# A change to a kernel

A Trainium2 kernel in Tile for eight cores. Each change is traced through the code before it is run; then its result is given, and at the end why.

## The inputs

From the reference program:

~~~python
kernel_name = 'mk_seq_preln_d1_jaxref_r8_865fb7'
~~~

The reference program's inputs, by name, type and shape, before any split over the cores:

~~~text
L0_attn_hidden_states: bfloat16 [8, 256, 256]
L0_attn_wq: bfloat16 [2048, 256]
L0_attn_wk: bfloat16 [512, 256]
L0_attn_wv: bfloat16 [512, 256]
L0_attn_wo: bfloat16 [256, 2048]
L0_attn_wq_s: bfloat16 [2048, 256]
L0_attn_wk_s: bfloat16 [512, 256]
L0_attn_wv_s: bfloat16 [512, 256]
L0_attn_wo_s: bfloat16 [256, 2048]
L0_ffn_gate_kernel: bfloat16 [256, 8]
L0_ffn_w0_kernel: bfloat16 [8, 256, 512]
L0_ffn_w1_kernel: bfloat16 [8, 256, 512]
L0_ffn_wo_kernel: bfloat16 [8, 512, 256]
~~~

## The kernel

This version passes the check below.

~~~python
import numpy as np
import ml_dtypes
from concourse import bass, mybir
from concourse.libnrt import PhysicalAddress, get_dma_mask_from_physical, logical_to_physical_core_id
F32 = mybir.dt.float32
BF = mybir.dt.bfloat16
AF = mybir.ActivationFunctionType
ALU = mybir.AluOpType
MESH = ("core_a", "core_b", "hbm")
SLOTS = 64
def input_shard_spec():
    return {"L0_attn_hidden_states": (MESH, None, None)}
def _consts():
    inv = 1.0 / 500000.0 ** (np.arange(0, 64, 2, dtype=np.float64) / 64)
    ang = np.arange(256, dtype=np.float64)[None, :] * inv[:, None]
    cos = np.tile(np.cos(ang), (4, 1))
    sin = np.tile(np.sin(ang), (4, 1))
    mask = np.where(np.arange(128)[:, None] > np.arange(128)[None, :], -1e30, 0.0)
    tri = np.triu(np.ones((128, 128)))
    slot = np.tile(np.arange(1, SLOTS + 1, dtype=np.float64), (128, 1))
    cap = np.where(tri > 0, 3e38, 0.0)
    return np.concatenate([cos, cos, -sin, sin, np.eye(128), mask, mask, mask, mask, tri, slot, cap], axis=1).astype(ml_dtypes.bfloat16)
def _address(arm, rank):
    logical = arm.logical - arm.logical % 8 + rank
    return PhysicalAddress.from_phys(logical_to_physical_core_id(logical, arm.node_id_4) % 128, node_id=arm.node_id_4)
def kernel(tc, ins, outs):
    nc = tc.nc
    x_d = ins["L0_attn_hidden_states"]
    out_d = outs[0]
    cst_d = nc.inline_tensor(_consts(), name="rope_ident")
    groups = [list(range(8))]
    from contextlib import ExitStack
    with ExitStack() as ctx:
        cp = ctx.enter_context(tc.sbuf_pool(name="cp", bufs=1))
        wp = ctx.enter_context(tc.sbuf_pool(name="wp", bufs=1))
        sm = ctx.enter_context(tc.sbuf_pool(name="sm", bufs=2))
        x_sb = cp.tile([128, 2, 256], BF, name="x_sb")
        nc.sync.dma_start(out=x_sb[:], in_=x_d[0].rearrange("(q p) c -> p q c", p=128))
        idt = cp.tile([128, 640], BF, name="idt")
        nc.scalar.dma_start(out=idt[:], in_=cst_d[:, 1024:1664])
        ident = idt[:, 0:128]
        cst = cp.tile([128, 1024], BF, name="cst")
        coscos = cst[:, 0:512].rearrange("p (a b) -> p a b", a=2)
        sinsin = cst[:, 512:1024].rearrange("p (a b) -> p a b", a=2)
        nc.scalar.preload_act_table(AF.Exp)
        wk_n = wp.tile([128, 4, 256], BF, name="wk_n")
        wq_n = [wp.tile([128, 4, 256], BF, name=f"wq_n{b}") for b in range(2)]
        wq_v = ins["L0_attn_wq"][:, :].rearrange("(n b p) c -> n p b c", p=128, n=4)
        nc.scalar.dma_start(out=wk_n[:], in_=ins["L0_attn_wk"][:, :].rearrange("(b p) c -> p b c", p=128))
        for b in range(2):
            nc.scalar.dma_start(out=wq_n[b][:], in_=wq_v[b])
        nc.scalar.dma_start(out=cst[:], in_=cst_d[:, 0:1024])
        dsp = cp.tile([128, 256 + SLOTS], BF, name="dsp")
        nc.scalar.dma_start(out=dsp[:], in_=cst_d[:, 1664:1920 + SLOTS])
        wq_p = wp.tile([128, 2048], BF, name="wq_p")
        wq_g = ins["L0_attn_wq"][1024:2048, :].rearrange("(i jh d) c -> i d jh c", i=4, d=32)
        for i in range(4):
            nc.sync.dma_start(out=wq_p[32 * i:32 * i + 32, :].rearrange("p (a c) -> p a c", c=256), in_=wq_g[i])
        gk = cp.tile([128, 2, 8], BF, name="gk")
        nc.sync.dma_start(out=gk[:], in_=ins["L0_ffn_gate_kernel"][:, :].rearrange("(k p) e -> p k e", p=128))
        wqT = wp.tile([128, 2, 1024], BF, name="wqT")
        wqT1 = wp.tile([128, 16, 128], BF, name="wqT1")
        wvT = wp.tile([128, 2, 512], BF, name="wvT")
        woT = wp.tile([128, 16, 256], BF, name="woT")
        nc.sync.dma_start_transpose(out=wvT[:], in_=ins["L0_attn_wv"][:, :])
        nc.sync.dma_start_transpose(out=wqT1[:], in_=wq_p[:])
        nc.sync.dma_start_transpose(out=woT[:], in_=ins["L0_attn_wo"][:, :])
        w0, w1, wo = [], [], []
        for e in range(8):
            for lst, nm, k in ((w0, "w0", 2), (w1, "w1", 2), (wo, "wo", 4)):
                t = wp.tile([128, k, 1024 // k], BF, name=f"{nm}_{e}")
                nc.sync.dma_start(out=t[:], in_=ins[f"L0_ffn_{nm}_kernel"][e].rearrange("(k p) m -> p k m", p=128))
                lst.append(t)
        nhalf = cp.tile([128, 1], F32, name="nhalf")
        nc.gpsimd.memset(nhalf[:], -0.5)
        v_sb = cp.tile([128, 2, 8, 65], BF, name="v_sb")
        nc.gpsimd.memset(v_sb[:, :, :, 64:65], 1.0)
        def stats(src, q):
            st = sm.tile([128, 6], F32, name="st", tag="st", bufs=4)
            nc.vector.bn_stats(out=st[:], in_=src[:, q, :])
            return spread_of(st)
        def spread_of(st):
            mv = sm.tile([128, 2], F32, name="mv", tag="mv", bufs=4)
            rs = sm.tile([128, 1], F32, name="rs", tag="rs", bufs=4)
            nc.vector.bn_aggr(out=mv[:], in_=st[:])
            nc.vector.tensor_scalar(out=rs[:], in0=mv[:, 1:2], scalar1=1e-5, scalar2=None, op0=ALU.add)
            nc.gpsimd.tensor_tensor(out=rs[:], in0=rs[:], in1=nhalf[:], op=ALU.pow)
            return mv, rs
        def scale(dst, src, q, mv, rs):
            return nc.vector.tensor_scalar(out=dst[:, q, :], in0=src[:, q, :], scalar1=mv[:, 0:1], scalar2=rs[:, 0:1],
                                           op0=ALU.subtract, op1=ALU.mult)
        xn = cp.tile([128, 2, 256], BF, name="xn")
        for q in range(2):
            xn_ins = scale(xn, x_sb, q, *stats(x_sb, q))
        xnT = cp.tile([128, 2, 256], BF, name="xnT")
        wkT = wp.tile([128, 2, 1024 // 2], BF, name="wkT")
        kR = cp.tile([128, 2, 2, 256], BF, name="kR")
        qR = cp.tile([128, 8, 2, 256], BF, name="qR")
        o_sb = cp.tile([128, 2, 2048], BF, name="o_sb")
        oT = cp.tile([128, 2, 16, 128], BF, name="oT")
        x1 = cp.tile([128, 2, 256], F32, name="x1")
        rl_all = cp.tile([128, 16, 4, 1], F32, name="rl_all")
        ones = cp.tile([128, 1], BF, name="ones")
        nc.vector.memset(ones[:], 1.0)
        with tc.psum_pool(name="psA", bufs=2, reuse_waits="tile") as ps, tc.manual_schedule(engines={mybir.EngineType.PE, mybir.EngineType.Pool}):
            turn = [0]
            def mtile(dt, shape):
                if turn[0] is not None:
                    turn[0] += 1
                    if turn[0] % 2 == 0:
                        return ps.tile(shape, dt, name="ma", tag="a%d" % (turn[0] // 2 % 2), bufs=1)
                return ps.tile(shape, dt, name="m", tag="m", bufs=2)
            def w_transpose(src):
                m = mtile(BF, [128, 2, 512])
                for cc in range(2):
                    for b in range(4):
                        nc.tensor.transpose(m[:, cc, b * 128:(b + 1) * 128], src[:, b, cc * 128:(cc + 1) * 128], ident)
                return m
            def x_transpose():
                m = mtile(BF, [128, 2, 256])
                for q in range(2):
                    for cc in range(2):
                        nc.tensor.transpose(m[:, cc, q * 128:(q + 1) * 128], xn[:, q, cc * 128:(cc + 1) * 128], ident)
                nc.vector.tensor_copy(out=xnT[:], in_=m[:])
            rope_n = [0]
            def rope(m, dst):
                raw = sm.tile([128, 2, 256], BF, name="raw", tag="raw", bufs=4)
                t1 = sm.tile([128, 2, 256], BF, name="t1", tag="t1", bufs=4)
                t2 = sm.tile([128, 2, 256], BF, name="t2", tag="t2", bufs=4)
                nc.scalar.copy(out=raw[:], in_=m[:])
                nc.vector.tensor_tensor(out=t1[:], in0=raw[:], in1=coscos, op=ALU.mult)
                nc.vector.tensor_tensor(out=t2[:], in0=raw[:, ::-1, :], in1=sinsin, op=ALU.mult)
                rope_n[0] += 1
                eng = nc.gpsimd if 4 <= rope_n[0] <= 8 else nc.vector
                eng.tensor_tensor(out=dst, in0=t1[:], in1=t2[:], op=ALU.add)
            def proj(stat):
                m = mtile(F32, [128, 2, 256])
                for h in range(2):
                    for cc in range(2):
                        nc.tensor.matmul(m[:, h, :], lhsT=stat(h, cc), rhs=xnT[:, cc, :],
                                         start=cc == 0, stop=cc == 1)
                return m
            def wk_block():
                m = w_transpose(wk_n)
                for cc in range(2):
                    for G in range(2):
                        nc.scalar.copy(
                            out=wkT[:, cc, G * 256:(G + 1) * 256].rearrange("p (h i d) -> p i h d", h=2, i=4),
                            in_=m[:, cc, G * 256:(G + 1) * 256].rearrange("p (i h d) -> p i h d", i=4, h=2))
            def wq_block(b):
                m = w_transpose(wq_n[b])
                for cc in range(2):
                    dst = wqT[:, cc, :].rearrange("p (jh i d) -> p i jh d", jh=8, i=4)[:, 2 * b:2 * b + 2]
                    src = m[:, cc, :].rearrange("p (i jh d) -> p i jh d", i=2, jh=8)
                    if cc == 0:
                        nc.scalar.copy(out=dst, in_=src)
                    else:
                        nc.vector.tensor_copy(out=dst, in_=src)
            def q_tile(t):
                def stat(h, cc):
                    if t < 4:
                        c0 = t * 256 + h * 128
                        return wqT[:, cc, c0:c0 + 128]
                    return wqT1[:, (t - 4) * 4 + h * 2 + cc, :]
                rope(proj(stat), qR[:, t])
            def k_tile(G):
                rope(proj(lambda h, cc: wkT[:, cc, G * 256 + h * 128:G * 256 + h * 128 + 128]), kR[:, G])
            def v_proj(kt):
                m = mtile(F32, [128, 512])
                for cc in range(2):
                    nc.tensor.matmul(m[:], lhsT=xnT[:, cc, kt * 128:(kt + 1) * 128], rhs=wvT[:, cc, :],
                                     start=cc == 0, stop=cc == 1)
                nc.scalar.copy(out=v_sb[:, kt, :, 0:64], in_=m[:].rearrange("p (g d) -> p g d", g=8))
            def scores_of(u):
                G, cols = u
                n = len(cols) * 128
                whole = len(cols) < 4
                diag = [c for c, (t, qt, kt) in enumerate(cols) if qt == kt]
                on_pe = whole
                runs = [(0, 4)] if len(diag) == 4 else [(c, 1) for c in diag]
                P = sm.tile([128, 4, 512], BF, name="P", tag="P", bufs=3)
                for heads in ((range(4),) if whole else (range(2), range(2, 4))):
                    sp = {i // 2: ps.tile([128, 2, 512], F32, name="s", tag="s", bufs=2) for i in heads[::2]}
                    c = 0
                    while c < len(cols):
                        t, qt, kt = cols[c]
                        w = 2 if cols[c + 1:c + 2] == [(t, qt + 1, kt)] else 1
                        for h in range(2):
                            for i in heads:
                                r = slice(32 * i, 32 * i + 32)
                                nc.tensor.matmul(sp[i // 2][:, i % 2, c * 128:(c + w) * 128],
                                                 lhsT=kR[r, G, h, kt * 128:(kt + 1) * 128],
                                                 rhs=qR[r, t, h, qt * 128:(qt + w) * 128],
                                                 start=h == 0 and c == 0, stop=not on_pe and h == 1 and c + w == len(cols))
                        c += w
                    for i in heads if on_pe else ():
                        for c, w in runs:
                            nc.tensor.matmul(sp[i // 2][:, i % 2, c * 128:(c + w) * 128], lhsT=ident,
                                             rhs=idt[:, 128:128 + w * 128], start=False, stop=c == runs[-1][0])
                    for pr, s in sp.items():
                        last_exp[0] = nc.scalar.activation(out=P[:, 2 * pr:2 * pr + 2, 0:n], in_=s[:, :, 0:n],
                                                           func=AF.Exp, scale=0.125)
                        if not on_pe:
                            yield
                            d = 4 // len(diag)
                            v = P[:, 2 * pr:2 * pr + 2, :].rearrange("p i (b k) -> p i b k", b=4)[:, :, diag[0]::d, :]
                            nc.vector.tensor_tensor(out=v, in0=v, in1=dsp[:, 128 + SLOTS:256 + SLOTS].unsqueeze(1).unsqueeze(1)
                                                    .broadcast_to([128, 2, len(diag), 128]), op=ALU.min)
                    yield u, P
            def scores(u):
                return list(scores_of(u))[-1]
            def half(s):
                return next(s)
            def attend(uP, only=None):
                (G, cols), P = uP
                os = []
                for t, qt in sorted({(t, qt) for t, qt, kt in cols if only is None or t in only}):
                    o = mtile(F32, [128, 4, 65])
                    for i in range(4):
                        for kt in range(qt + 1):
                            c = cols.index((t, qt, kt)) * 128
                            nc.tensor.matmul(o[:, i, :], lhsT=P[:, i, c:c + 128], rhs=v_sb[:, kt, 4 * G + i, :],
                                             start=kt == 0, stop=kt == qt)
                    os.append((t, qt, o))
                for t, qt, o in os:
                    nc.vector.reciprocal(out=rl_all[:, t * 2 + qt], in_=o[:, :, 64:65])
                for t, qt, o in os:
                    nc.vector.tensor_tensor(out=o_sb[:, qt, :].rearrange("p (g j d) -> p j g d", g=8, j=4)[:, t % 4, 4 * G:4 * G + 4, :],
                                            in0=o[:, :, 0:64], in1=rl_all[:, t * 2 + qt].broadcast_to([128, 4, 64]), op=ALU.mult)
            def chunks(G, jp):
                return [(4 * G + i) * 2 + jp for i in range(4)]
            def o_transpose(G, pairs, dve=False):
                m = mtile(BF, [128, 8, 128])
                for x, (jp, qt) in enumerate(pairs):
                    for k, n in enumerate(chunks(G, jp)):
                        nc.tensor.transpose(m[:, x * 4 + k, :], o_sb[:, qt, n * 128:(n + 1) * 128], ident)
                for x, (jp, qt) in enumerate(pairs):
                    dst = oT[:, qt].rearrange("p (g jp) k -> p jp g k", jp=2)[:, jp, 4 * G:4 * G + 4, :]
                    (nc.scalar.copy if x and not dve else nc.vector.tensor_copy)(out=dst, in_=m[:, x * 4:x * 4 + 4])
            proj_out = {}
            def proj_chunks(qt, G, jps):
                if 2 not in proj_out:
                    proj_out[2] = ps.tile([128, 2, 512], F32, name="po", tag="s", bufs=2)
                    for q in range(2):
                        proj_out[q] = proj_out[2][:, q, 0:256]
                for n in (n for jp in jps for n in chunks(G, jp)):
                    nc.tensor.matmul(proj_out[qt], lhsT=oT[:, qt, n, :], rhs=woT[:, n, :], start=n == 0, stop=n == 15)
            gc = cp.tile([128, 2, 2, 8], BF, name="gc")
            def gate_terms():
                m = mtile(F32, [128, 8])
                for cc in range(2):
                    nc.tensor.matmul(m[:], lhsT=mean_w[:], rhs=gk[:, cc, :], start=cc == 0, stop=cc == 1)
                gf = sm.tile([128, 2, 8], F32, name="gf")
                nc.vector.tensor_tensor(out=gf[:], in0=gk[:], in1=m[:].unsqueeze(1).broadcast_to([128, 2, 8]), op=ALU.subtract)
                nc.vector.tensor_copy(out=gc[:, 0], in_=gf[:])
                nc.vector.tensor_tensor(out=gc[:, 1], in0=gf[:], in1=gc[:, 0], op=ALU.subtract)
            def residual(qt):
                for dst in (xa, x1):
                    nc.vector.tensor_tensor(out=dst[:, qt, :], in0=proj_out[qt], in1=x_sb[:, qt, :], op=ALU.add)
                nc.vector.tensor_tensor(out=xb[:, qt, :], in0=x1[:, qt, :], in1=xa[:, qt, :], op=ALU.subtract)
            def normalize(q, st=None):
                mv, rs = spread_of(st) if st else stats(x1, q)
                if st:
                    return mv, rs
                nc.gpsimd.tensor_scalar(out=xh[:, q, :], in0=x1[:, q, :], scalar1=mv[:, 0:1], scalar2=rs[:, 0:1],
                                        op0=ALU.subtract, op1=ALU.mult)
                return rs
            def moments(q):
                st = sm.tile([128, 6], F32, name="st", tag="st", bufs=4)
                nc.vector.bn_stats(out=st[:], in_=x1[:, q, :])
                return st
            def normalize_act(q, mv, rs):
                nb = sm.tile([128, 1], F32, name="nb")
                nc.vector.tensor_scalar(out=nb[:], in0=mv[:, 0:1], scalar1=rs[:, 0:1], scalar2=-1.0, op0=ALU.mult, op1=ALU.mult)
                nc.scalar.activation(out=xh[:, q, :], in_=x1[:, q, :], func=AF.Identity, scale=rs[:, 0:1], bias=nb[:, 0:1])
            def transposed(src, dst, q):
                m = mtile(BF, [128, 2, 128])
                for cc in range(2):
                    nc.tensor.transpose(m[:, cc, :], src[:, q, cc * 128:(cc + 1) * 128], ident)
                nc.scalar.copy(out=dst[:, q], in_=m[:])
            def spin(n):
                for k in range(n):
                    nc.tensor.matmul(warm[:, k % 2, :], lhsT=junk[:, 0:128], rhs=junk[:], start=True, stop=True)
            def logits(q):
                m = mtile(F32, [128, 8])
                terms = [(xaT, 0), (xaT, 1), (xbT, 0)]
                for n, (src, g) in enumerate(terms):
                    for cc in range(2):
                        nc.tensor.matmul(m[:], lhsT=src[:, q, cc, :], rhs=gc[:, g, cc, :], start=n == cc == 0, stop=n == 2 and cc == 1)
                return m
            def top2(m):
                top = sm.tile([128, 8], F32, name="top")
                nc.vector.max(out=top[:], in_=m[:])
                return top
            def select(q, m, top):
                nc.vector.tensor_scalar(out=sel[:, q, :], in0=m[:], scalar1=top[:, 1:2], scalar2=None, op0=ALU.is_ge)
            def keep(m):
                lg = sm.tile([128, 8], F32, name="lg")
                nc.scalar.copy(out=lg[:], in_=m[:])
                return lg
            th = cp.tile([128, 2, 2], F32, name="th")
            def lead(q, top, rs):
                nc.vector.tensor_scalar(out=th[:, q, 0:1], in0=top[:, 0:1], scalar1=top[:, 1:2], scalar2=rs[:, 0:1],
                                        op0=ALU.subtract, op1=ALU.mult)
                nc.scalar.activation(out=th[:, q, 0:1], in_=th[:, q, 0:1], func=AF.Tanh, scale=0.5)
            def weights(args, gathered=True):
                c1 = sm.tile([128, 2, 8], F32, name="c1")
                for q, lg, top in args:
                    nc.vector.tensor_scalar(out=th[:, q, 1:2], in0=th[:, q, 0:1], scalar1=-0.5, scalar2=0.5, op0=ALU.mult, op1=ALU.add)
                    nc.vector.tensor_scalar(out=c1[:, q, :], in0=lg[:], scalar1=top[:, 0:1], scalar2=th[:, q, 0:1],
                                            op0=ALU.is_equal, op1=ALU.mult)
                for q, lg, top in args:
                    nc.vector.tensor_scalar(out=comb[:, q, :], in0=lg[:], scalar1=top[:, 1:2], scalar2=th[:, q, 1:2],
                                            op0=ALU.is_ge, op1=ALU.mult)
                for q, lg, top in args:
                    nc.vector.tensor_tensor(out=comb[:, q, :], in0=comb[:, q, :], in1=c1[:, q, :], op=ALU.add)
                    if gathered:
                        nc.gpsimd.tensor_tensor(
                            out=Wm[:, q].rearrange("p (a b) k -> p a b k", b=2),
                            in0=Pm[:, q].rearrange("p (a b) k -> p a b k", b=2),
                            in1=pairs(comb[:, q, :], q).unsqueeze(3).broadcast_to([128, 4, 2, SLOTS]), op=ALU.mult)
            def pairs(v, q):
                v = v.rearrange("p (a b) -> p a b", b=2)
                return v[:, :, ::-1] if q else v
            def count(q):
                m = mtile(F32, [128, 8])
                nc.tensor.matmul(m[:], lhsT=dsp[:, 0:128], rhs=sel[:, q, :], start=True, stop=True)
                return m
            def number(q, m):
                nc.vector.tensor_tensor(out=pos[:, q, :], in0=m[:], in1=sel[:, q, :], op=ALU.mult)
            def place(q):
                nc.vector.tensor_tensor(
                    out=Pm[:, q].rearrange("p (a b) k -> p a b k", b=2),
                    in0=dsp[:, 128:128 + SLOTS].unsqueeze(1).unsqueeze(1).broadcast_to([128, 4, 2, SLOTS]),
                    in1=pairs(pos[:, q, :], q).unsqueeze(3).broadcast_to([128, 4, 2, SLOTS]), op=ALU.is_equal)
            def gather(q):
                m = [mtile(F32, [128, 4, 2, SLOTS]) if q else ps.tile([128, 4, 2, SLOTS], F32, name="g0", tag="s", bufs=2)
                     for _ in range(2)]
                for cc in range(2):
                    nc.tensor.matmul(m[cc][:, :, :, :].rearrange("p a b k -> p (a b k)"), lhsT=xh[:, q, cc * 128:(cc + 1) * 128],
                                     rhs=Pm[:, q].rearrange("p e k -> p (e k)"), start=True, stop=True)
                return m
            def gathered(q, m):
                for a in range(0, 4, 2 if q else 4):
                    b = a + 2 if q else 4
                    for cc in range(2):
                        dst = xg[:, cc].rearrange("p (a b) s k -> p a (b s) k", b=2)
                        dst = dst[:, :, 2:0:-1, :] if q else dst[:, :, 0::3, :]
                        (nc.vector.tensor_copy if cc else nc.scalar.copy)(out=dst[:, a:b], in_=m[cc][:, a:b])
            def unplace(q):
                m = mtile(BF, [128, 4, 128])
                for a in range(4):
                    nc.tensor.transpose(m[:, a, :], Wm[:, q, 2 * a:2 * a + 2, :].rearrange("p b k -> p (b k)"), ident)
                nc.vector.tensor_copy(out=WT[:, q], in_=m[:, 0:3])
                for b in range(2):
                    r = slice(b * 64, b * 64 + 64)
                    nc.vector.tensor_copy(out=WL[r, q, b ^ q, :], in_=m[r, 3, :])
            def up(q, e):
                return q, e, act(up_cols(htile(), e, lambda cc: xhT[:, q, cc, :], 0, 128))
            def htile():
                return ps.tile([128, 2, 512], F32, name="h", tag="s", bufs=2)
            def up_cols(h, e, rhs, c0, c1):
                for n, w_ in enumerate((w0, w1)):
                    for mc in range(4):
                        for cc in range(2):
                            nc.tensor.matmul(h[:, n, mc * 128 + c0:mc * 128 + c1], lhsT=w_[e][:, cc, mc * 128:(mc + 1) * 128],
                                             rhs=rhs(cc), start=cc == 0, stop=cc == 1)
                return h
            def slots(e, s0, s1):
                return lambda cc: xg[:, cc, e, s0:s1].rearrange("p s k -> p (s k)")
            def act(h, parts=1):
                sl = sm.tile([128, 512], BF, name="sl", tag="sl", bufs=3)
                it = sm.tile([128, 4, 128], BF, name="it", tag="it", bufs=3)
                nc.scalar.activation(out=sl[:], in_=h[:, 0, :], func=AF.Silu)
                w = 512 // parts
                for c in range(0, 512, w):
                    nc.vector.tensor_tensor(out=it[:].rearrange("p a b -> p (a b)")[:, c:c + w], in0=h[:, 1, c:c + w], in1=sl[:, c:c + w],
                                            op=ALU.mult)
                return it
            def up_half(e, q):
                b = (e & 1) ^ q
                h = early[e] if e in early else early.setdefault(e, htile())
                up_cols(h, e, slots(e, b, b + 1), b * 64, b * 64 + 64)
            def up_g(e):
                if e in early:
                    up_half(e, 1)
                    return e, act(early[e])
                return e, act(up_cols(htile(), e, slots(e, 0, 2), 0, 128), 2 if e == 7 else 1)
            pair_y = {}
            def down_g(e, it):
                y = mtile(F32, [128, 256])
                for k in range(4):
                    nc.tensor.matmul(y[:], lhsT=it[:, k, :], rhs=wo[e][:, k, :], start=k == 0, stop=k == 3)
                a, b = divmod(e, 2)
                if b == 0 or a == 3:
                    pair_y[e if a == 3 else a] = [sm.tile([128, 256], BF, name="ys", tag="ys", bufs=6) for _ in range(1 if a == 3 else 2)]
                if a == 3:
                    nc.scalar.copy(out=pair_y[e][0][:], in_=y[:])
                else:
                    nc.scalar.copy(out=pair_y[a][b][0:64, :], in_=y[0:64, :])
                    nc.scalar.copy(out=pair_y[a][1 - b][64:128, :], in_=y[64:128, :])
            def spread(acc, a):
                for q in range(2):
                    nc.tensor.matmul(acc[q][:], lhsT=WT[:, q, a, :] if a < 3 else WL[:, q, a - 6, :],
                                     rhs=pair_y[a][q if a < 3 else 0][:], start=False, stop=a == 7)
            def down(q, e, it):
                y = mtile(F32, [128, 256])
                for k in range(4):
                    nc.tensor.matmul(y[:], lhsT=it[:, k, :], rhs=wo[e][:, k, :], start=k == 0, stop=k == 3)
                nc.vector.scalar_tensor_tensor(out=(ob if e == 7 else x2)[:, q, :], in0=y[:], scalar=comb[:, q, e:e + 1],
                                               in1=(x2 if e else x1)[:, q, :], op0=ALU.mult, op1=ALU.add)
            def checks():
                nc.vector.tensor_reduce(out=lim[:, 2:3], in_=pos[:], axis=mybir.AxisListType.XY, op=ALU.max)
                nc.vector.tensor_scalar(out=bad[:, 2:3], in0=lim[:, 2:3], scalar1=float(SLOTS), scalar2=None, op0=ALU.is_gt)
                nc.vector.tensor_tensor(out=bad[:, 1:2], in0=bad[:, 0:1], in1=bad[:, 2:3], op=ALU.add)
            def checks_sum():
                m = mtile(F32, [1, 2])
                nc.tensor.matmul(m[:], lhsT=ones[:], rhs=bad[:, 0:2], start=True, stop=True)
                nc.vector.tensor_copy(out=cnt[:], in_=m[:])
            def check_rows():
                flat = rl_all[:].rearrange("p a b c -> p (a b c)")
                nc.vector.tensor_reduce(out=lim[:, 0:1], in_=flat, axis=mybir.AxisListType.X, op=ALU.min)
                nc.vector.tensor_reduce(out=lim[:, 1:2], in_=flat, axis=mybir.AxisListType.X, op=ALU.max)
                nc.vector.tensor_scalar(out=bad[:, 2:3], in0=lim[:, 0:1], scalar1=1e-30, scalar2=None, op0=ALU.is_lt)
                nc.vector.tensor_scalar(out=bad[:, 1:2], in0=lim[:, 1:2], scalar1=1e30, scalar2=None, op0=ALU.is_gt)
                nc.vector.tensor_tensor(out=bad[:, 0:1], in0=bad[:, 2:3], in1=bad[:, 1:2], op=ALU.add)
            def safe_attention():
                for t in range(8):
                    G = t // 4
                    for i in range(4):
                        r = slice(32 * i, 32 * i + 32)
                        c0 = ((4 * G + i) * 4 + t % 4) * 64
                        for qt in range(2):
                            nk = (qt + 1) * 128
                            S = mtile(F32, [128, 256])
                            for h in range(2):
                                nc.tensor.matmul(S[:, 0:nk], lhsT=qR[r, t, h, qt * 128:(qt + 1) * 128], rhs=kR[r, G, h, 0:nk],
                                                 start=h == 0, stop=False)
                            nc.tensor.matmul(S[:, qt * 128:nk], lhsT=idt[:, 128:256], rhs=ident, start=False, stop=True)
                            mx = sm.tile([128, 2], F32, name="mx")
                            nc.vector.tensor_reduce(out=mx[:, 0:1], in_=S[:, 0:nk], axis=mybir.AxisListType.X, op=ALU.max)
                            nc.vector.tensor_scalar(out=mx[:, 1:2], in0=mx[:, 0:1], scalar1=-0.125, scalar2=None, op0=ALU.mult)
                            Ps = sm.tile([128, 2, 128], BF, name="Ps")
                            nc.scalar.activation(out=Ps[:, 0:qt + 1, :].rearrange("p a b -> p (a b)"), in_=S[:, 0:nk], func=AF.Exp,
                                                 bias=mx[:, 1:2], scale=0.125)
                            pm = mtile(BF, [128, 2, 128])
                            pT = sm.tile([128, 2, 128], BF, name="pT")
                            for kt in range(qt + 1):
                                nc.tensor.transpose(pm[:, kt, :], Ps[:, kt, :], ident)
                            nc.vector.tensor_copy(out=pT[:, 0:qt + 1, :], in_=pm[:, 0:qt + 1, :])
                            o = mtile(F32, [128, 65])
                            for kt in range(qt + 1):
                                nc.tensor.matmul(o[:], lhsT=pT[:, kt, :], rhs=v_sb[:, kt, 4 * G + i, :], start=kt == 0, stop=kt == qt)
                            nc.vector.reciprocal(out=mx[:, 0:1], in_=o[:, 64:65])
                            nc.vector.tensor_scalar(out=o_sb[:, qt, c0:c0 + 64], in0=o[:, 0:64], scalar1=mx[:, 0:1], scalar2=None,
                                                    op0=ALU.mult)
                for qt in range(2):
                    for G in range(2):
                        o_transpose(G, [(0, qt), (1, qt)])
                    proj_out.clear()
                    proj_chunks(qt, 0, (0, 1))
                    proj_chunks(qt, 1, (0, 1))
                    residual(qt)
                    rs = normalize(qt)
                    transposed(xa, xaT, qt)
                    transposed(xb, xbT, qt)
                    m = logits(qt)
                    top = top2(m)
                    lead(qt, top, rs)
                    weights([(qt, keep(m), top)], False)
            def dense_moe():
                for qt in range(2):
                    transposed(xh, xhT, qt)
                    for e in range(8):
                        down(*up(qt, e))
            last_exp = [None]
            U = [(0, [(t, 0, 0), (t, 1, 0), (t, 1, 1)]) for t in range(4)]
            U.append((1, [(t, 0, 0) for t in range(4, 8)]))
            U += [(1, [(t, 1, kt) for t in (a, a + 1) for kt in range(2)]) for a in (4, 6)]
            xh = cp.tile([128, 2, 256], BF, name="xh")
            xhT = cp.tile([128, 2, 2, 128], BF, name="xhT")
            xaT = cp.tile([128, 2, 2, 128], BF, name="xaT")
            xbT = cp.tile([128, 2, 2, 128], BF, name="xbT")
            mean_w = cp.tile([128, 128], BF, name="mean_w")
            nc.gpsimd.memset(mean_w[:], 1.0 / 256)
            comb = cp.tile([128, 2, 8], F32, name="comb")
            lim = cp.tile([128, 3], F32, name="lim")
            bad = cp.tile([128, 4], BF, name="bad")
            cnt = cp.tile([1, 2], mybir.dt.int32, name="cnt")
            x2 = cp.tile([128, 2, 256], F32, name="x2")
            sel = cp.tile([128, 2, 8], BF, name="sel")
            pos = cp.tile([128, 2, 8], BF, name="pos")
            Pm = cp.tile([128, 2, 8, SLOTS], BF, name="Pm")
            Wm = cp.tile([128, 2, 8, SLOTS], BF, name="Wm")
            xg = cp.tile([128, 2, 8, 2, SLOTS], BF, name="xg")
            WT = cp.tile([128, 2, 3, 128], BF, name="WT")
            WL = cp.tile([128, 2, 2, 128], BF, name="WL")
            xa = cp.tile([128, 2, 256], BF, name="xa")
            xb = cp.tile([128, 2, 256], BF, name="xb")
            ob = cp.tile([128, 2, 256], BF, name="ob")
            every = [cp.tile([128, 7, 256], BF, name=f"every{q}") for q in range(2)]
            junk = cp.tile([128, 512], BF, name="junk")
            nc.vector.memset(junk[:], 0.0)
            jp = ps.tile([128, 2, 512], F32, name="jp", tag="s", bufs=2)
            for n in range(9):
                nc.tensor.matmul(jp[:, n % 2, :], lhsT=junk[:, 0:128], rhs=junk[:], start=True, stop=True)
            with tc.issue_after(xn_ins.ins):
                wk_block()
            x_transpose()
            wq_block(0)
            wq_block(1)
            k_tile(0)
            q_tile(0)
            q_tile(1)
            v_proj(0)
            v_proj(1)
            q_tile(2)
            p0 = scores(U[0])
            q_tile(3)
            p1 = scores(U[1])
            attend(p0)
            k_tile(1)
            q_tile(4)
            p2 = scores(U[2])
            attend(p1)
            q_tile(5)
            q_tile(6)
            q_tile(7)
            p3 = scores(U[3])
            attend(p2)
            gate_terms()
            ET = mybir.EngineType
            early = {}
            with tc.manual_schedule(engines={ET.PE, ET.Pool, ET.DVE, ET.Activation}):
                if True:
                    s4, s5, s6 = [scores_of(u) for u in U[4:]]
                    half(s5)
                    half(s5)
                    half(s5)
                    o_transpose(0, [(0, 0), (0, 1)], True)
                    attend(p3)
                    half(s4)
                    p5 = half(s5)
                    half(s4)
                    half(s4)
                    o_transpose(0, [(1, 0), (1, 1)], True)
                    attend(p5)
                    half(s6)
                    p4 = half(s4)
                    half(s6)
                    attend(p4, (4, 5))
                    half(s6)
                    proj_chunks(0, 0, (0, 1))
                    attend(p4, (6, 7))
                    p6 = half(s6)
                    o_transpose(1, [(0, 0), (0, 1)])
                    nc.scalar.preload_act_table(AF.Silu)
                    proj_chunks(1, 0, (0, 1))
                    attend(p6)
                    proj_chunks(0, 1, (0,))
                    proj_chunks(1, 1, (0,))
                    o_transpose(1, [(1, 0), (1, 1)])
                    proj_chunks(0, 1, (1,))
                    residual(0)
                    proj_chunks(1, 1, (1,))
                    check_rows()
                    warm = ps.tile([128, 2, 512], F32, name="warm", tag="s", bufs=2)
                    r0 = normalize(0)
                    transposed(xa, xaT, 0)
                    transposed(xb, xbT, 0)
                    spin(2)
                    residual(1)
                    transposed(xa, xaT, 1)
                    l0 = logits(0)
                    t0 = top2(l0)
                    select(0, l0, t0)
                    g0 = keep(l0)
                    spin(1)
                    transposed(xb, xbT, 1)
                    c0 = count(0)
                    spin(1)
                    m1 = moments(1)
                    number(0, c0)
                    nc.gpsimd.memset(WL[:], 0.0)
                    turn[0] = None
                    l1 = logits(1)
                    mv1, r1 = normalize(1, m1)
                    acc = [ps.tile([128, 256], F32, name=f"acc{q}", tag=f"a{q}", bufs=1) for q in range(2)]
                    for n, x_ in enumerate((xa, xb)):
                        for q in range(2):
                            nc.tensor.matmul(acc[q][:], lhsT=ident, rhs=x_[:, q, :], start=n == 0, stop=False)
                    t1 = top2(l1)
                    select(1, l1, t1)
                    g1 = keep(l1)
                    c1 = count(1)
                    place(0)
                    number(1, c1)
                    normalize_act(1, mv1, r1)
                    spin(1)
                    m0 = gather(0)
                    place(1)
                    gathered(0, m0)
                    lead(0, t0, r0)
                    lead(1, t1, r1)
                    gathered(1, gather(1))
                    up_half(0, 0)
                    weights([(0, g0, t0), (1, g1, t1)])
                    hs = []
                    for e in range(8):
                        hs.append(up_g(e))
                        if e == 4:
                            checks_sum()
                        if e > 0:
                            down_g(*hs[e - 1])
                        if e == 1:
                            checks()
                        if e == 2:
                            unplace(0)
                        if e == 3:
                            unplace(1)
                        if e in (4, 5, 7):
                            spread(acc, e - 4 if e < 6 else 2)
                        if e == 5:
                            engines = [ET.PE, ET.Activation, ET.DVE, ET.Pool]
                            n_redo = nc.values_load(cnt[0:1, 1:2], engines=engines, min_val=0, max_val=512)
                    spread(acc, 6)
                    down_g(*hs[7])
                    spread(acc, 7)
                    nc.vector.tensor_copy(out=ob[:, 0, :], in_=acc[0][:])
                    nc.scalar.copy(out=ob[:, 1, :], in_=acc[1][:])
            with tc.If(n_redo > 0, preferred_fallthrough_block=False):
                n_unsafe = nc.values_load(cnt[0:1, 0:1], engines=engines, min_val=0, max_val=256)
                with tc.If(n_unsafe > 0):
                    safe_attention()
                dense_moe()
            with tc.collective(replica_groups=groups, shared_outs=[h[:] for h in every], sems=2) as cc:
                for arm in tc.SwitchCoreId([mybir.EngineType.Pool, mybir.EngineType.SP], n=128):
                    rank = arm.logical % 8
                    root = _address(arm, 0)
                    if rank:
                        for q in range(2):
                            cc.remote_dma(every[q][:, rank - 1, :], ob[:, q, :], remote_sem=cc.sems[q], pid=root.pnc,
                                          routing_id=root.rid, dma_engine_mask=get_dma_mask_from_physical(arm.pa.phys, root.phys))
                    else:
                        nc.sync.dma_start(out=out_d[0].rearrange("(q p) d -> p q d", p=128), in_=ob[:])
                        cc.wait_entry_barrier(synchronizes=[h[:] for h in every])
                        total = sum(get_dma_mask_from_physical(_address(arm, r).phys, arm.pa.phys).bit_count() for r in range(1, 8))
                        for q in range(2):
                            cc.wait_inc(cc.sems[q], total, acquire=[every[q][:]])
                            nc.sync.dma_start(out=out_d[1:8, q * 128:(q + 1) * 128, :].rearrange("r p d -> p r d"), in_=every[q][:])
~~~

## The check

Each version is built for the chip and then run in the instruction-level simulator with its race detector on. The run must end, and the outputs must be finite and agree with the reference within bounds. A version can fail by a data race, a semaphore race, a deadlock, NaN or inf, wrong values, a read of memory that it has not written, or a refusal by the build. The simulator fills memory that was never written with NaN and refuses most reads of bytes that still belong to an earlier tile. Tile gives a tile its slot at its first write; tiles of one tag take their slots in the order in which the code first writes them, while other ready work may be reordered; a deadlock over slots is found when the kernel is built.

## Change 1, to the kernel above

~~~diff
--- before.py
+++ after.py
@@ -204,7 +204,7 @@
                             yield
                             d = 4 // len(diag)
                             v = P[:, 2 * pr:2 * pr + 2, :].rearrange("p i (b k) -> p i b k", b=4)[:, :, diag[0]::d, :]
-                            nc.vector.tensor_tensor(out=v, in0=v, in1=dsp[:, 128 + SLOTS:256 + SLOTS].unsqueeze(1).unsqueeze(1)
+                            (nc.vector if cols[0][0] == 6 else nc.gpsimd).tensor_tensor(out=v, in0=v, in1=dsp[:, 128 + SLOTS:256 + SLOTS].unsqueeze(1).unsqueeze(1)
                                                     .broadcast_to([128, 2, len(diag), 128]), op=ALU.min)
                     yield u, P
             def scores(u):
@@ -537,22 +537,22 @@
                     half(s5)
                     half(s5)
                     half(s5)
+                    p5 = half(s5)
                     o_transpose(0, [(0, 0), (0, 1)], True)
                     attend(p3)
                     half(s4)
-                    p5 = half(s5)
                     half(s4)
                     half(s4)
+                    p4 = half(s4)
                     o_transpose(0, [(1, 0), (1, 1)], True)
                     attend(p5)
                     half(s6)
-                    p4 = half(s4)
                     half(s6)
+                    half(s6)
+                    p6 = half(s6)
+                    proj_chunks(0, 0, (0, 1))
                     attend(p4, (4, 5))
-                    half(s6)
-                    proj_chunks(0, 0, (0, 1))
                     attend(p4, (6, 7))
-                    p6 = half(s6)
                     o_transpose(1, [(0, 0), (0, 1)])
                     nc.scalar.preload_act_table(AF.Silu)
                     proj_chunks(1, 0, (0, 1))
~~~

### Trace

1. The diff, hunk by hunk.
   - Hunk 1, `scores_of`: the causal `ALU.min` on `P` goes to `nc.gpsimd` unless `cols[0][0] == 6`. Operands are `P` (tag "P", 3 slots) and `dsp`, with `v` of shape [128, 2, len(diag), 128] in bf16.
   - Hunk 2, manual block: `p5 = half(s5)` moves ahead of the first `o_transpose`. `p4 = half(s4)` moves ahead of the second. All remaining `half(s6)` calls and `proj_chunks(0, 0, (0, 1))` move ahead of `attend(p4, (4, 5))`. PSUM tag "s" (2 slots), tag "P" and the mtile tags are involved.

2. Which units reach the changed line? Only `not on_pe`, that is `len(cols) == 4`: U[4], U[5] and U[6]. Their `cols[0][0]` are 4, 4 and 6. So s4 and s5 run the min on Pool, and s6 stays on DVE.

3. Does each generator receive the right number of calls, and does the kept value come from the right yield? Each heads pass has one `pr`. The yields are: 1 after exp pr0 (None), 2 after min pr0 (`u, P`), 3 after exp pr1 (None), 4 after min pr1 (`u, P`). New counts: s5 has three `half` calls, then `p5`; s4 has three, then `p4`; s6 has three, then `p6`. Each is the fourth yield, so both mins are emitted before any attend, and no StopIteration arises.

4. Is the Pool operand legal? `v` and the `dsp` cap view are both SBUF tiles, so the rule that GpSimd cannot touch PSUM is not engaged. The exp that reads PSUM stays on ScalarE. For s4, diag = [0,1,2,3], d = 1, and v is [128,2,4,128]. For s5, diag = [1,3], d = 2, `1::2`, and v is [128,2,2,128]. The cap is `dsp[:, 192:320]`, and dsp is 320 wide. Three free dimensions with a zero-step broadcast match the existing Pool multiply on `Wm`. The Trainium skill does not list Pool ALU ops one by one; `pow`, `mult` and `add` already run there, and elementwise max is named among its work.

5. Are the values the same? Min selects one operand: 3e38 where allowed, 0 where masked. bf16 inputs are exact in fp32, so an inf from exp still becomes 3e38 or 0.

6. Is the cross-engine order covered? ACT exp writes `P[:, 0:2]`, Pool min rewrites it, ACT exp then writes `P[:, 2:4]` (disjoint), Pool min rewrites that, and PE reads it in attend. All are accesses of one Tile tile, so their RAW edges get semaphores. In place, each Q7 core touches its own 16 partitions, so the stale-core hazard between consecutive Pool instructions does not apply.

7. Can "P" run out of slots? First writes are p0, p1, p2, p3, P5, P4, P6. P5 reuses p1's slot (`attend(p1)` is earlier), P4 reuses p2's (`attend(p2)` earlier), and P6 reuses p3's. `attend(p3)` is still before the first `half(s6)`. P5, P4 and P6 fill three slots, and no fourth is written.

8. Does tag "s" form a cycle? First-write order is s5a, s5b, s4a, s4b, s6a, s6b, po, as before. s6a waits for exp s4a, s6b for exp s4b, and po for exp s6a. Each exp is earlier on ACT and needs only earlier PE matmuls. Closed by the order of the halves.

9. mtile turns up to attend(p6): o_transpose, attend(p3) twice, o_transpose, attend(p5) twice, attend(p4) twice and twice, o_transpose, attend(p6) twice. `proj_chunks` draws none, so the alternation of m, a0 and a1 is unchanged.

10. With PE, Pool, DVE and ACT all in written order, can the new order lock? DVE has attend(p5), min s6 pr0, min s6 pr1, then the p4 reciprocals. The second min needs exp s6b, which needs PE s6b, which precedes attend(p4) on PE. Pool's four mins need only s5 and s4 exps, and precede `normalize`. The earlier Pool rope adds feed qR for q5 and below and depend on earlier work. No back edge exists.

11. Does the moved `proj_chunks(0, 0, (0, 1))` read written data? It needs `oT[:, 0]` chunks of G=0, jp 0 and 1, written by the two `o_transpose(0, ...)` calls above it. n = 0 comes first, so `start` still opens proj_out[0], whose bank is separate from proj_out[1] (512 fp32 each).

12. Do later transposes still follow their writers? `o_transpose(1, [(0, 0), (0, 1)])` needs t = 4, 5: qt 0 from p4, qt 1 from p5, both attended earlier. jp 1 needs p4 (6,7) and p6, attended before its call.

13. No fault was found. The riskiest access is the Pool rewrite of `P` between ACT and PE; Tile's tracking of that tile, with `p5`/`p4` taken at the fourth yield, closes it. The forecast is a pass, with Pool's acceptance of `min` as the residue of doubt.

Verdict before the run: it passes the check (chance of passing: 90 in 100).

### Result

The version was refused by the build.

~~~text
AssertionError: tensor_tensor on nc.gpsimd: min with in0 dt.bfloat16, in1 dt.bfloat16 and out dt.bfloat16 has no Pool-engine datapath: with a floating-point out the Pool engine runs only pow, or add, subtract and mult on floating-point inputs (neuron-cc: NCC_IBIR766 "the Pool engine only supports pow/add/subtract/mult for float TensorTensor", or NCC_IXCG966 / NCC_IXCG083 when in0 is a 32- or 64-bit integer); use nc.vector.tensor_tensor
~~~

## Why change 1 failed

Another version passed the same check. Against the failing version:

~~~diff
--- before.py
+++ after.py
@@ -204,8 +204,12 @@
                             yield
                             d = 4 // len(diag)
                             v = P[:, 2 * pr:2 * pr + 2, :].rearrange("p i (b k) -> p i b k", b=4)[:, :, diag[0]::d, :]
-                            (nc.vector if cols[0][0] == 6 else nc.gpsimd).tensor_tensor(out=v, in0=v, in1=dsp[:, 128 + SLOTS:256 + SLOTS].unsqueeze(1).unsqueeze(1)
-                                                    .broadcast_to([128, 2, len(diag), 128]), op=ALU.min)
+                            if cols[0][0] == 6:
+                                nc.vector.tensor_tensor(out=v, in0=v, in1=dsp[:, 128 + SLOTS:256 + SLOTS].unsqueeze(1).unsqueeze(1)
+                                                        .broadcast_to([128, 2, len(diag), 128]), op=ALU.min)
+                            else:
+                                nc.gpsimd.affine_select(out=v, in_=v, pattern=[[0, 2], [0, len(diag)], [1, 128]],
+                                                        compare_op=ALU.is_ge, fill=0.0, base=0, channel_multiplier=-1)
                     yield u, P
             def scores(u):
                 return list(scores_of(u))[-1]
~~~

The change sends the causal clamp to the Pool engine: `(nc.vector if cols[0][0] == 6 else nc.gpsimd).tensor_tensor(out=v, in0=v, ..., op=ALU.min)`. `v` is a view of `P`, a BF tile, and the cap is a slice of `dsp`, also BF. The message states the rule: with a floating-point out, a Pool `tensor_tensor` runs only `pow`, or `add`, `subtract` and `mult` on floating-point inputs. `min` on three bf16 operands is outside that list, so the builder asserts.

The call is reached only by units of four columns. U[4] and U[5] have `cols[0][0]` equal to 4 and take the Pool arm; U[6] has 6 and stays on VectorE. The first Pool clamp emitted is likely that of `s5`, since `half(s5)` comes first in the block; the message does not say which call raised it.

The repair keeps `min` on `nc.vector` for U[6] and gives the Pool arm `affine_select` with `compare_op=ALU.is_ge`, `fill=0.0` and `channel_multiplier=-1`. It keeps an element where the column index is at least the partition index and writes 0 elsewhere, which is the upper triangle that the cap encoded. No Pool `min` remains, so the fault is cured rather than hidden. One difference stays: the cap also bounded kept values at 3e38, and the select does not.

On a chip. The build refuses this version, so no program exists and nothing reaches a chip.

The trace in hindsight. Step 4 went wrong. It granted that "The Trainium skill does not list Pool ALU ops one by one", then closed the operation with "`pow`, `mult` and `add` already run there, and elementwise max is named among its work". The first three are exactly ops that the message allows, so they say nothing of `min`. The mention of max stands in the GPSIMD page's engine-selection table, which sends elementwise add/mul/max to VectorE and lists GPSIMD under "Don't use".

In the printed kernel, every Pool `tensor_tensor` is `pow`, `add` or `mult`, while each `ALU.min` or `ALU.max` is on `nc.vector`. That pattern marked `min` as the one unproven op. Step 13 did name Pool's acceptance of `min` as the remaining doubt, yet ranked the ordering of `P` above it.

The reordering steps 3 and 7 to 12 agree with the result in so far as the passing version keeps the new order. Step 10 is loose on one point: the Pool rope adds are calls 4 to 8, which write `qR` for tiles 2 to 5 and also `kR` for G = 1; they are all written before the block, so its conclusion stands.

To carry over. When a floating-point `tensor_tensor` moves from `nc.vector` to `nc.gpsimd`, check the ALU op itself as well as the operands' memory: by the message, Pool takes only `pow`, `add`, `subtract` and `mult` there, so `min` must stay on VectorE or be replaced.
